# A change to a kernel

A Trainium2 kernel in Tile for eight cores. Each change is traced through the code before it is run; then its result is given, and at the end why.

## The kernel

This version passes the check below. Lines that stand in the diff are not repeated here, as marked.

~~~python
# ... lines 1 to 5 stand in the diff
ACTF = mybir.ActivationFunctionType
ALU = mybir.AluOpType
AX = mybir.AxisListType
EPS = 1e-5
NEG = -3.0e38
def input_shard_spec():
    return {
# ... lines 13 to 37 stand in the diff
        tc.sbuf_pool(name="work", bufs=3) as kp,
        tc.psum_pool(name="ps", bufs=2) as pp,
# ... lines 40 to 359 stand in the diff
~~~

## The check

Each version is built for the chip and then run in the instruction-level simulator with its race detector on. The run must end, and the outputs must be finite and agree with the reference within bounds. A version can fail by a data race, a semaphore race, a deadlock, NaN or inf, wrong values, a read of memory that it has not written, or a refusal by the build. The simulator fills memory that was never written with NaN and refuses most reads of bytes that still belong to an earlier tile. Tile gives a tile its slot at its first write; tiles of one tag take their slots in the order in which the code first writes them, while other ready work may be reordered; a deadlock over slots is found when the kernel is built.

## Change 1, to the kernel above

~~~diff
--- before.py
+++ after.py
@@ -1,5 +1,5 @@
+import ml_dtypes
 import numpy as np
-import concourse.bass as bass
 from concourse import mybir
 F32 = mybir.dt.float32
 BF16 = mybir.dt.bfloat16
@@ -13,25 +13,36 @@
         "x": (("core_a", "core_b", "hbm"), None, None),
         "ctx_1024": (("core_a", "core_b", "hbm"), None, None),
     }
-def _constants():
-    d = np.arange(128)
+def _const_bf16():
     ident = np.eye(128, dtype=np.float32)
-    m4 = (d[:, None] // 4 == np.arange(32)[None, :]).astype(np.float32)
-    mq = ((d[:, None] // 8) % 4 == np.arange(4)[None, :]).astype(np.float32)
-    fold = (d[:, None] % 64 == d[None, :] % 64).astype(np.float32)
-    sel = np.zeros((128, 2), np.float32)
-    for r in range(8):
-        for s in range(2):
-            sel[r * 2 + s, s] = 1.0 / 16.0
     ones_row = np.zeros((128, 128), np.float32)
     ones_row[0] = 1.0
-    return np.concatenate([ident, m4, mq, fold, sel, ones_row], axis=1)
+    return np.concatenate([ident, ones_row], axis=1).astype(ml_dtypes.bfloat16)
+def _const_f32():
+    d = np.arange(128)
+    mq = ((d[:, None] // 8) % 4 == np.arange(4)[None, :]).astype(np.float32)
+    mb = (d[:, None] // 64 == np.arange(2)[None, :]).astype(np.float32)
+    mbr = ((d[:, None] // 32) % 2 == np.arange(2)[None, :]).astype(np.float32)
+    m4 = (d[:, None] // 4 == np.arange(32)[None, :]).astype(np.float32)
+    return np.concatenate([mq, mb, mbr, m4], axis=1)
+def _const_late():
+    d = np.arange(128)
+    fold = (d[:, None] % 64 == d[None, :] % 64).astype(np.float32) / 16.0
+    ident = np.eye(128, dtype=np.float32)
+    one = np.ones((128, 128), np.float32)
+    epsr = np.tile(np.array([[0.0, EPS / 8.0]], np.float32), (128, 8))
+    return np.concatenate([fold, ident, one, epsr], axis=1)
 def kernel(tc, ins, outs):
     nc = tc.nc
     x, ctx, out = ins["x"], ins["ctx_1024"], outs[0]
     groups = [list(range(8))]
-    consts = nc.inline_tensor(_constants(), name="consts")
-    NCST = 128 + 32 + 4 + 128 + 2 + 128
+    d_cb = nc.inline_tensor(_const_bf16(), name="d_cb")
+    d_cf = nc.inline_tensor(_const_f32(), name="d_cf")
+    d_cl = nc.inline_tensor(_const_late(), name="d_cl")
+    PE = nc.tensor
+    isq = 1.0 / float(np.sqrt(np.float32(8.0)))
+    def row(n):
+        return ins[n].rearrange("(o d) -> o d", o=1)
     with (
         tc.sbuf_pool(name="w", bufs=1) as wp,
         tc.sbuf_pool(name="big", bufs=1) as bp,
@@ -40,320 +51,393 @@
     ):
         x_sb = bp.tile([128, 4, 2, 128], BF16, name="x_sb")
         c_sb = bp.tile([128, 8, 128], BF16, name="c_sb")
-        cst = wp.tile([128, NCST], F32, name="cst")
-        wqkvo = wp.tile([128, 4, 128], BF16, name="wqkvo")
+        cb = wp.tile([128, 256], BF16, name="cb")
+        cf = wp.tile([128, 40], F32, name="cf")
+        cl = wp.tile([128, 400], F32, name="cl")
+        wq = [wp.tile([128, 128], BF16, name="w_" + n) for n in "qkvo"]
         wff = wp.tile([128, 128], BF16, name="wff")
         lin = wp.tile([128, 2, 2, 32], BF16, name="lin")
-        rows = wp.tile([16, 128], BF16, name="rows")
-        linb = wp.tile([128, 256], BF16, name="linb")
-        bo_bc = wp.tile([128, 128], BF16, name="bo_bc")
-        fb_bc = wp.tile([128, 128], BF16, name="fb_bc")
-        xv = x.rearrange("(G b) (p tt) d -> G (b p) tt d", G=4, tt=2)
-        cv = ctx.rearrange("(T b) k d -> T (b k) d", b=2)
-        nc.sync.dma_start(out=x_sb[:, :, :, :], in_=xv.rearrange("G p tt d -> p G tt d"))
-        nc.scalar.dma_start(out=c_sb[:, :, :], in_=cv.rearrange("T p d -> p T d"))
-        nc.sync.dma_start(out=cst[:], in_=consts[:, :])
-        for i, n in enumerate(["Wq", "Wk", "Wv", "Wo"]):
-            eng = nc.sync if i % 2 == 0 else nc.scalar
-            eng.dma_start(out=wqkvo[:, i, :], in_=ins["L0_xattn_" + n][:, :])
-        nc.gpsimd.memset(rows[:], 0.0)
-        nc.gpsimd.memset(linb[:], 0.0)
+        rowsA = wp.tile([3, 128], BF16, name="rowsA")
+        rowsB = wp.tile([4, 128], BF16, name="rowsB")
+        lrow = wp.tile([1, 512], BF16, name="lrow")
+        xv = x.rearrange("(G b) (p tt) d -> G (b p) tt d", G=4, tt=2).rearrange("G p tt d -> p G tt d")
+        cv = ctx.rearrange("(T b) k d -> T (b k) d", b=2).rearrange("T p d -> p T d")
+        nc.sync.dma_start(out=x_sb[:, 0:2, :, :], in_=xv[:, 0:2, :, :])
+        nc.scalar.dma_start(out=c_sb[:, 0:4, :], in_=cv[:, 0:4, :])
+        nc.sync.dma_start(out=cb[:], in_=d_cb[:, :])
+        nc.scalar.dma_start(out=wq[1][:], in_=ins["L0_xattn_Wk"][:, :])
+        nc.sync.dma_start(out=wq[0][:], in_=ins["L0_xattn_Wq"][:, :])
+        nc.scalar.dma_start(out=wq[2][:], in_=ins["L0_xattn_Wv"][:, :])
+        nc.sync.dma_start(out=cf[:], in_=d_cf[:, :])
         g = nc.gpsimd
-        for i, n in enumerate(["L0_xattn_bq", "L0_xattn_bk", "L0_xattn_bv"]):
-            g.dma_start(out=rows[i : i + 1, :], in_=ins[n].rearrange("(o d) -> o d", o=1))
+        for i, n in enumerate(["bq", "bk", "bv"]):
+            g.dma_start(out=rowsA[i : i + 1, :], in_=row("L0_xattn_" + n))
+        nc.sync.dma_start(out=x_sb[:, 2:4, :, :], in_=xv[:, 2:4, :, :])
+        nc.sync.dma_start(out=c_sb[:, 4:8, :], in_=cv[:, 4:8, :])
+        nc.sync.dma_start(out=wq[3][:], in_=ins["L0_xattn_Wo"][:, :])
         for i, n in enumerate(["so", "si"]):
-            g.dma_start(
-                out=rows[3 + i : 4 + i, :],
-                in_=ins[f"L0_ffn_{n}_conv_w"].rearrange("(o g) f -> o (g f)", o=1),
-            )
-            for hf in range(2):
-                c0 = hf * 64 + i * 32
-                g.dma_start(out=rows[5:6, c0 : c0 + 32], in_=ins[f"L0_ffn_{n}_gamma"].rearrange("(o d) -> o d", o=1))
-                g.dma_start(out=rows[6:7, c0 : c0 + 32], in_=ins[f"L0_ffn_{n}_beta"].rearrange("(o d) -> o d", o=1))
-                g.dma_start(out=lin[:, hf, i, :], in_=ins[f"L0_ffn_{n}_lin_w"][:, :])
-            g.dma_start(out=linb[0:1, i * 128 : i * 128 + 128], in_=ins[f"L0_ffn_{n}_lin_b"].rearrange("(o d) -> o d", o=1))
+            g.dma_start(out=rowsB[0:1, i * 32 : i * 32 + 32], in_=row(f"L0_ffn_{n}_gamma"))
+            g.dma_start(out=rowsB[1:2, i * 32 : i * 32 + 32], in_=row(f"L0_ffn_{n}_beta"))
+            g.dma_start(out=rowsB[2 + i : 3 + i, :], in_=ins[f"L0_ffn_{n}_conv_w"].rearrange("(o g) f -> o (g f)", o=1))
+        nc.sync.dma_start(out=lrow[:, 384:512], in_=row("L0_xattn_bo"))
+        nc.sync.dma_start(out=cl[:], in_=d_cl[:, :])
         nc.sync.dma_start(out=wff[:], in_=ins["L0_ffn_weight"][:, :])
-        nc.sync.dma_start(out=bo_bc[:], in_=ins["L0_xattn_bo"].rearrange("(o d) -> o d", o=1).broadcast_to([128, 128]))
-        nc.sync.dma_start(out=fb_bc[:], in_=ins["L0_ffn_bias"].rearrange("(o d) -> o d", o=1).broadcast_to([128, 128]))
-        c_id, c_m4, c_mq, c_fold, c_sel, c_ones = (
-            cst[:, 0:128], cst[:, 128:160], cst[:, 160:164], cst[:, 164:292], cst[0:16, 292:294], cst[:, 294:422]
-        )
-        nc.scalar.preload_act_table_set("natural_log_exp_and_others")
-        ident = wp.tile([128, 128], BF16, name="ident")
-        nc.vector.tensor_copy(ident[:], c_id)
-        ones_row = wp.tile([128, 128], BF16, name="ones_row")
-        nc.vector.tensor_copy(ones_row[:], c_ones)
-        wT_ps = pp.tile([128, 4, 128], BF16, name="wT_ps", tag="mm")
-        for i in range(3):
-            nc.tensor.transpose(wT_ps[:, i, :], wqkvo[:, i, :], ident[:])
-        wo_perm = wp.tile([128, 2, 8, 8], BF16, name="wo_perm")
-        nc.gpsimd.tensor_copy(wo_perm[:], wqkvo[:, 3, :].rearrange("o (hp h2 e) -> o h2 hp e", hp=8, h2=2))
-        nc.tensor.transpose(wT_ps[:, 3, :], wo_perm[:].rearrange("o a b c -> o (a b c)"), ident[:])
+        for i, n in enumerate(["so", "si"]):
+            nc.sync.dma_start(out=lin[:, 0, i, :], in_=ins[f"L0_ffn_{n}_lin_w"][:, :])
+            nc.sync.dma_start(out=lrow[:, i * 128 : i * 128 + 128], in_=row(f"L0_ffn_{n}_lin_b"))
+        nc.sync.dma_start(out=lrow[:, 256:384], in_=row("L0_ffn_bias"))
+        ident, ones1 = cb[:, 0:128], cb[0:1, 128:256]
+        c_mq, c_mb, c_mbr, c_m4 = cf[:, 0:4], cf[:, 4:6], cf[:, 6:8], cf[:, 8:40]
+        c_fold, c_idf, c_one1, c_eps = cl[:, 0:128], cl[:, 128:256], cl[0:1, 256:384], cl[0:1, 384:400]
+        nc.scalar.preload_act_table(ACTF.Sqrt)
+        warm = wp.tile([128, 128], BF16, name="warm")
+        nc.vector.memset(warm[:], 0.0)
+        wm_ps = pp.tile([128, 128], F32, name="wm_ps", tag="av", bufs=1)
+        for i in range(30):
+            PE.matmul(wm_ps[:], warm[:], warm[:], start=True, stop=True)
+        epsc = wp.tile([128, 1], F32, name="epsc")
+        nc.vector.memset(epsc[:], EPS)
+        half = wp.tile([128, 2], F32, name="half")
+        nc.vector.memset(half[:], -0.5)
+        st1 = bp.tile([128, 8, 6], F32, name="st1")
+        mv1 = bp.tile([128, 8, 2], F32, name="mv1")
+        rs1 = bp.tile([128, 8], F32, name="rs1")
+        nb1 = bp.tile([128, 8], F32, name="nb1")
+        xn1 = bp.tile([128, 8, 128], BF16, name="xn1")
+        x8 = x_sb[:].rearrange("p a b d -> p (a b) d")
+        def ln1_stats(hf):
+            s = slice(hf * 4, hf * 4 + 4)
+            for i in range(hf * 4, hf * 4 + 4):
+                nc.vector.bn_stats(st1[:, i, :], x8[:, i, :])
+            for i in range(hf * 4, hf * 4 + 4):
+                nc.vector.bn_aggr(mv1[:, i, :], st1[:, i, :])
+            nc.scalar.activation(rs1[:, s], mv1[:, s, 1], ACTF.Sqrt, bias=epsc[:])
+            nc.vector.reciprocal(rs1[:, s], rs1[:, s])
+            nc.vector.scalar_tensor_tensor(nb1[:, s], mv1[:, s, 0], -1.0, rs1[:, s], ALU.mult, ALU.mult)
+        def ln1_apply(hf):
+            for i in range(hf * 4, hf * 4 + 4):
+                if i % 2 == 0:
+                    nc.vector.tensor_scalar(
+                        xn1[:, i, :], x8[:, i, :], mv1[:, i, 0:1], rs1[:, i : i + 1], ALU.subtract, ALU.mult)
+                else:
+                    nc.scalar.activation(
+                        xn1[:, i, :], x8[:, i, :], ACTF.Identity, bias=nb1[:, i : i + 1], scale=rs1[:, i : i + 1])
         wT = wp.tile([128, 4, 128], BF16, name="wT")
-        nc.vector.tensor_copy(wT[:], wT_ps[:])
-        vt_ps = pp.tile([128, 16], BF16, name="vt_ps", tag="mm")
-        nc.tensor.transpose(vt_ps[:], rows[:], ident[0:16, 0:16])
-        cols = wp.tile([128, 16], F32, name="cols")
-        nc.vector.tensor_copy(cols[:], vt_ps[:])
-        lt_ps = pp.tile([128, 128], BF16, name="lt_ps", tag="mm")
-        nc.tensor.transpose(lt_ps[:], lin[:].rearrange("c a b g -> c (a b g)"), ident[:])
-        LIN = wp.tile([128, 2, 256], BF16, name="LIN")
-        nc.gpsimd.memset(LIN[:], 0.0)
-        for hf in range(2):
-            for br in range(2):
-                p0 = hf * 64 + br * 32
-                nc.vector.tensor_copy(LIN[p0 : p0 + 32, hf, br * 128 : br * 128 + 128], lt_ps[p0 : p0 + 32, :])
-        cmat = wp.tile([128, 2, 32], BF16, name="cmat")
-        for br in range(2):
-            nc.vector.tensor_scalar(cmat[:, br, :], c_m4, cols[:, 3 + br : 4 + br], None, ALU.mult)
-        bvp = wp.tile([128, 2, 8, 8], BF16, name="bvp")
-        bv_b = wp.tile([128, 128], BF16, name="bv_b")
-        wov_ps = pp.tile([128, 128], F32, name="wov_ps", tag="mm")
-        woT = wp.tile([128, 128], BF16, name="woT")
-        woT_ps = pp.tile([128, 128], BF16, name="woT_ps", tag="mm")
-        nc.tensor.transpose(woT_ps[:], wqkvo[:, 3, :], ident[:])
-        nc.vector.tensor_copy(woT[:], woT_ps[:])
-        nc.gpsimd.memset(bv_b[:], 1.0)
-        nc.gpsimd.tensor_scalar(bv_b[:], bv_b[:], cols[:, 2:3], None, ALU.mult)
-        nc.tensor.matmul(wov_ps[:], bv_b[:], woT[:], start=True, stop=True)
-        bo2 = wp.tile([128, 128], F32, name="bo2")
-        nc.vector.tensor_add(bo2[:], wov_ps[:], bo_bc[:])
+        def wtr(i):
+            t = pp.tile([128, 128], BF16, name="wT_ps", tag="mm")
+            PE.transpose(t[:], wq[i][:], ident)
+            nc.vector.tensor_copy(wT[:, i, :], t[:])
         ctxT = bp.tile([128, 8, 128], BF16, name="ctxT")
-        for hf in range(2):
+        kT = bp.tile([128, 1024], BF16, name="kT")
+        vall = bp.tile([128, 8, 16, 2, 9], BF16, name="vall")
+        for b2 in range(2):
+            nc.gpsimd.tensor_copy(
+                vall[:, :, :, b2, 8].rearrange("p a b -> p (a b)"), c_mb[:, b2 : b2 + 1].broadcast_to([128, 128]))
+        def ctx_tr(hf):
             t_ps = pp.tile([128, 4, 128], BF16, name="t_ps", tag="mm")
             for i in range(4):
-                nc.tensor.transpose(t_ps[:, i, :], c_sb[:, hf * 4 + i, :], ident[:])
-            nc.scalar.copy(ctxT[:, hf * 4 : hf * 4 + 4, :], t_ps[:])
-        kT = bp.tile([128, 1024], BF16, name="kT")
-        vall = bp.tile([128, 8, 16, 2, 9], BF16, name="vall")
-        nc.gpsimd.memset(vall[:].rearrange("p a b c d -> p (a b c d)"), 0.0)
-        for b2 in range(2):
-            nc.gpsimd.memset(vall[b2 * 64 : b2 * 64 + 64, :, :, b2, 8:9], 1.0)
-        for hf in range(2):
-            k_ps = pp.tile([128, 512], F32, name="k_ps", tag="mm")
-            nc.tensor.matmul(k_ps[:], wT[:, 1, :], ctxT[:, hf * 4 : hf * 4 + 4, :], start=True, stop=True)
-            nc.vector.tensor_scalar(kT[:, hf * 512 : hf * 512 + 512], k_ps[:], cols[:, 1:2], None, ALU.add)
-        for hf in range(2):
-            v_ps = pp.tile([128, 4, 128], F32, name="v_ps", tag="mm")
+                PE.transpose(t_ps[:, i, :], c_sb[:, hf * 4 + i, :], ident)
+            nc.vector.tensor_copy(ctxT[:, hf * 4 : hf * 4 + 4, :], t_ps[:])
+        def k_proj(hf):
+            k_ps = pp.tile([128, 512], F32, name="k_ps", tag="sc")
+            PE.matmul(k_ps[:], wT[:, 1, :], ctxT[:, hf * 4 : hf * 4 + 4, :], start=True, stop=True)
+            nc.scalar.activation(kT[:, hf * 512 : hf * 512 + 512], k_ps[:], ACTF.Identity, bias=colsA[:, 1:2])
+        def v_proj(hf):
+            v_ps = pp.tile([128, 4, 128], F32, name="v_ps", tag="sc")
             for i in range(4):
-                nc.tensor.matmul(v_ps[:, i, :], ctxT[:, hf * 4 + i, :], wT[:, 2, :], start=True, stop=True)
+                PE.matmul(v_ps[:, i, :], ctxT[:, hf * 4 + i, :], wT[:, 2, :], start=True, stop=True)
             for b2 in range(2):
-                ps = slice(b2 * 64, b2 * 64 + 64)
-                nc.vector.tensor_copy(
-                    vall[ps, hf * 4 : hf * 4 + 4, :, b2, 0:8],
-                    v_ps[ps, :, :].rearrange("p t (h e) -> p t h e", e=8),
-                )
-        def layernorm(src, dst, ntile, nm):
-            st = kp.tile([128, ntile, 6], F32, name="st_" + nm, tag="st")
-            mv = kp.tile([128, ntile, 2], F32, name="mv_" + nm, tag="mv")
-            rs = kp.tile([128, ntile], F32, name="rs_" + nm, tag="rs")
-            for i in range(ntile):
-                nc.vector.bn_stats(st[:, i, :], src(i))
-            for i in range(ntile):
-                nc.vector.bn_aggr(mv[:, i, :], st[:, i, :])
-            nc.vector.tensor_scalar(rs[:], mv[:, :, 1], EPS, None, ALU.add)
-            nc.scalar.activation(rs[:], rs[:], ACTF.Ln)
-            nc.scalar.activation(rs[:], rs[:], ACTF.Exp, scale=-0.5)
-            for i in range(ntile):
-                nc.vector.tensor_scalar(dst(i), src(i), mv[:, i, 0:1], rs[:, i : i + 1], ALU.subtract, ALU.mult)
-        xn1 = bp.tile([128, 4, 2, 128], BF16, name="xn1")
-        xnT = bp.tile([128, 4, 128, 2], BF16, name="xnT")
+                nc.scalar.activation(
+                    vall[:, hf * 4 : hf * 4 + 4, :, b2, 0:8],
+                    v_ps[:].rearrange("p t (h e) -> p t h e", e=8), ACTF.Copy, scale=c_mb[:, b2 : b2 + 1])
+        xnT = bp.tile([128, 8, 128], BF16, name="xnT")
         qT = bp.tile([128, 1024], BF16, name="qT")
         qbd = bp.tile([128, 4, 1024], BF16, name="qbd")
-        xb = bp.tile([128, 4, 2, 128], F32, name="xb")
-        for hf in range(2):
-            layernorm(
-                lambda i: x_sb[:, hf * 2 + i // 2, i % 2, :],
-                lambda i: xn1[:, hf * 2 + i // 2, i % 2, :],
-                4, "ln1",
-            )
-            t_ps = pp.tile([128, 2, 2, 128], BF16, name="xt_ps", tag="mm")
+        def q_proj(hf):
+            t_ps = pp.tile([128, 4, 128], BF16, name="xt_ps", tag="mm")
             for i in range(4):
-                nc.tensor.transpose(t_ps[:, i // 2, i % 2, :], xn1[:, hf * 2 + i // 2, i % 2, :], ident[:])
-            nc.scalar.copy(xnT[:, hf * 2 : hf * 2 + 2, :, :].rearrange("d g p t -> d g t p"), t_ps[:])
-            q_ps = pp.tile([128, 512], F32, name="q_ps", tag="mm")
-            nc.tensor.matmul(
-                q_ps[:], wT[:, 0, :], xnT[:, hf * 2 : hf * 2 + 2, :, :].rearrange("d g p t -> d (g p t)"),
-                start=True, stop=True,
-            )
+                PE.transpose(t_ps[:, i, :], xn1[:, hf * 4 + i, :], ident)
+            nc.vector.tensor_copy(xnT[:, hf * 4 : hf * 4 + 4, :], t_ps[:])
+            q_ps = pp.tile([128, 512], F32, name="q_ps", tag="sc")
+            for G2 in range(2):
+                PE.matmul(
+                    q_ps[:, G2 * 256 : G2 * 256 + 256], wT[:, 0, :],
+                    xnT[:, hf * 4 + G2 * 2 : hf * 4 + G2 * 2 + 2, :].rearrange("d t p -> d p t"),
+                    start=True, stop=True)
             cs = slice(hf * 512, hf * 512 + 512)
-            nc.vector.tensor_scalar(qT[:, cs], q_ps[:], cols[:, 0:1], None, ALU.add)
+            nc.scalar.activation(qT[:, cs], q_ps[:], ACTF.Identity, bias=colsA[:, 0:1])
             for j in range(4):
                 nc.vector.tensor_scalar(qbd[:, j, cs], qT[:, cs], c_mq[:, j : j + 1], None, ALU.mult)
-        for G in range(4):
-            nc.gpsimd.tensor_tensor(
-                xb[:, G, :, :], x_sb[:, G, :, :], bo2[:].unsqueeze(1).broadcast_to([128, 2, 128]), ALU.add
-            )
-        oT = bp.tile([128, 4, 128, 2], BF16, name="oT")
+        colsA = wp.tile([128, 3], F32, name="colsA")
+        ln1_stats(0)
+        wtr(1)
+        ctx_tr(0)
+        wtr(0)
+        ca_ps = pp.tile([128, 3], BF16, name="ca_ps", tag="mm")
+        PE.transpose(ca_ps[:], rowsA[:], ident[0:3, 0:3])
+        nc.vector.tensor_copy(colsA[:], ca_ps[:])
+        ln1_apply(0)
+        k_proj(0)
+        q_proj(0)
+        wtr(2)
+        ln1_stats(1)
+        nc.scalar.preload_act_table(ACTF.Exp)
+        oT = bp.tile([128, 4, 256], BF16, name="oT")
         x1 = bp.tile([128, 4, 2, 128], F32, name="x1")
-        xn2 = bp.tile([128, 4, 2, 128], BF16, name="xn2")
+        fx = bp.tile([128, 4, 2, 2, 128], BF16, name="fx")
         xn2T = bp.tile([128, 4, 2, 128], BF16, name="xn2T")
-        x1b = bp.tile([128, 4, 2, 128], F32, name="x1b")
         xc_ps = pp.tile([128, 512], F32, name="xc_ps", tag="xc", bufs=1)
         bst = bp.tile([128, 2, 6], F32, name="bst")
-        isq = 1.0 / float(np.sqrt(np.float32(8.0)))
-        for G in range(4):
-            av = pp.tile([128, 2, 2, 8, 9], F32, name="av", tag="av", bufs=1)
-            for gp in range(2):
-                sc = pp.tile([128, 2, 512], F32, name="sc", tag="sc")
-                for gi in range(2):
-                    gq = gp * 2 + gi
-                    pr = slice(gq * 32, gq * 32 + 32)
-                    for T2 in range(2):
-                        for b2 in range(2):
-                            c0 = G * 256 + T2 * 128 + b2 * 64
-                            nc.tensor.matmul(
-                                sc[b2 * 64 : b2 * 64 + 64, gi, T2 * 256 : T2 * 256 + 256],
-                                kT[pr, c0 : c0 + 64],
-                                qbd[pr, :, c0 : c0 + 64],
-                                start=True, stop=True,
-                                tile_position=(gq * 32, b2 * 64),
-                            )
-                pt = kp.tile([128, 2, 2, 4, 64], BF16, name="pt", tag="pt")
-                nc.scalar.activation(
-                    pt[:].rearrange("p a b c d -> p (a b c d)"), sc[:].rearrange("p a b -> p (a b)"), ACTF.Exp, scale=isq
-                )
-                for gi in range(2):
-                    for T2 in range(2):
-                        for j in range(4):
-                            h = (gp * 2 + gi) * 4 + j
-                            h2, hp = h % 2, h // 2
-                            nc.tensor.matmul(
-                                av[h2 * 64 : h2 * 64 + 64, T2, :, hp, :],
-                                pt[:, gi, T2, j, :],
-                                vall[:, G * 2 + T2, h, :, :],
-                                start=True, stop=True,
-                                tile_position=(0, h2 * 64),
-                            )
+        cmat = wp.tile([128, 2, 32], BF16, name="cmat")
+        S = {}
+        def scores(G, gp):
+            sc = pp.tile([128, 2, 512], F32, name="sc", tag="sc")
+            for gi in range(2):
+                gq = gp + 2 * gi
+                pr = slice(gq * 32, gq * 32 + 32)
+                for T2 in range(2):
+                    for b2 in range(2):
+                        c0 = G * 256 + T2 * 128 + b2 * 64
+                        PE.matmul(
+                            sc[b2 * 64 : b2 * 64 + 64, gi, T2 * 256 : T2 * 256 + 256],
+                            kT[pr, c0 : c0 + 64], qbd[pr, :, c0 : c0 + 64],
+                            start=True, stop=True, tile_position=(gq * 32, b2 * 64))
+            pt = kp.tile([128, 2, 2, 4, 64], BF16, name="pt", tag="pt")
+            nc.scalar.activation(
+                pt[:].rearrange("p a b c d -> p (a b c d)"), sc[:].rearrange("p a b -> p (a b)"), ACTF.Exp, scale=isq)
+            S["pt", G, gp] = pt
+        def avmm(G, gp):
+            if gp == 0:
+                S["av", G] = pp.tile([128, 2, 2, 8, 9], F32, name="av", tag="av", bufs=1)
+            av, pt = S["av", G], S["pt", G, gp]
+            for T2 in range(2):
+                for j in range(4):
+                    for gi in range(2):
+                        h = (gp + 2 * gi) * 4 + j
+                        PE.matmul(
+                            av[gi * 64 : gi * 64 + 64, T2, :, gp * 4 + j, :], pt[:, gi, T2, j, :],
+                            vall[:, G * 2 + T2, h, :, :], start=True, stop=True, tile_position=(0, gi * 64))
+        def post1(G):
+            av = S["av", G]
             rl = kp.tile([128, 32], F32, name="rl", tag="rl")
             o = kp.tile([128, 2, 2, 8, 8], BF16, name="o", tag="o")
             avv = av[:].rearrange("p a b c e -> p (a b c) e")
             nc.vector.reciprocal(rl[:], avv[:, :, 8])
             nc.vector.tensor_tensor(
                 o[:].rearrange("p a b c e -> p (a b c) e"), avv[:, :, 0:8],
-                rl[:].unsqueeze(2).broadcast_to([128, 32, 8]), ALU.mult,
-            )
+                rl[:].unsqueeze(2).broadcast_to([128, 32, 8]), ALU.mult)
+            wo_ps = pp.tile([128, 2, 128], F32, name="wo_ps", tag="mm")
+            S["wo", G] = wo_ps
             oT_ps = pp.tile([128, 256], F32, name="oT_ps", tag="mm")
             for T2 in range(2):
                 for b2 in range(2):
                     for h2 in range(2):
                         c0 = T2 * 128 + b2 * 64
-                        nc.tensor.matmul(
+                        PE.matmul(
                             oT_ps[h2 * 64 : h2 * 64 + 64, c0 : c0 + 64],
-                            o[:, T2, b2, :, :].rearrange("p a b -> p (a b)"),
-                            ident[:, h2 * 64 : h2 * 64 + 64],
-                            start=True, stop=True,
-                            tile_position=(0, h2 * 64),
-                        )
-            nc.vector.tensor_copy(oT[:, G, :, :], oT_ps[:].rearrange("p (a b) -> p a b", b=2))
-            wo_ps = pp.tile([128, 2, 128], F32, name="wo_ps", tag="mm")
+                            o[:, T2, b2, :, :].rearrange("p a b -> p (a b)"), ident[:, h2 * 64 : h2 * 64 + 64],
+                            start=True, stop=True, tile_position=(0, h2 * 64))
+            nc.vector.tensor_scalar(oT[:, G, :], oT_ps[:], colsA[:, 2:3], None, ALU.add)
             for tt in range(2):
-                nc.tensor.matmul(wo_ps[:, tt, :], oT[:, G, :, tt], wT[:, 3, :], start=True, stop=True)
-            nc.vector.tensor_add(x1[:, G, :, :], wo_ps[:], xb[:, G, :, :])
-            layernorm(lambda i: x1[:, G, i, :], lambda i: xn2[:, G, i, :], 2, "ln2")
+                PE.matmul(wo_ps[:, tt, :], ident, x_sb[:, G, tt, :], start=True, stop=False)
+                PE.matmul(wo_ps[:, tt, :], ones1, lrow[:, 384:512], start=False, stop=False)
+                PE.matmul(
+                    wo_ps[:, tt, :], oT[:, G, :].rearrange("p (a b) -> p a b", b=2)[:, :, tt], wT[:, 3, :],
+                    start=False, stop=True)
+        def post2(G):
+            wo_ps = S["wo", G]
+            st = kp.tile([128, 2, 6], F32, name="st2", tag="st2")
+            mv = kp.tile([128, 2, 2], F32, name="mv2", tag="mv2")
+            ve = kp.tile([128, 2], F32, name="ve2", tag="ve2")
+            rs = kp.tile([128, 2], F32, name="rs2", tag="rs2")
+            nb = kp.tile([128, 2], F32, name="nb2", tag="nb2")
+            for i in range(2):
+                nc.vector.bn_stats(st[:, i, :], wo_ps[:, i, :])
+            for i in range(2):
+                nc.vector.bn_aggr(mv[:, i, :], st[:, i, :])
+            nc.vector.tensor_scalar(ve[:], mv[:, :, 1], EPS, None, ALU.add)
+            nc.gpsimd.tensor_tensor(rs[:], ve[:], half[:], ALU.pow)
+            nc.vector.scalar_tensor_tensor(nb[:], mv[:, :, 0], -1.0, rs[:], ALU.mult, ALU.mult)
+            for i in range(2):
+                nc.scalar.activation(
+                    fx[:, G, i, 1, :], wo_ps[:, i, :], ACTF.Identity, bias=nb[:, i : i + 1], scale=rs[:, i : i + 1])
+            nc.scalar.copy(x1[:, G, :, :], wo_ps[:])
+        def post3(G):
             t_ps = pp.tile([128, 2, 128], BF16, name="x2t_ps", tag="mm")
             for tt in range(2):
-                nc.tensor.transpose(t_ps[:, tt, :], xn2[:, G, tt, :], ident[:])
+                PE.transpose(t_ps[:, tt, :], fx[:, G, tt, 1, :], ident)
             nc.vector.tensor_copy(xn2T[:, G, :, :], t_ps[:])
             hf = G // 2
             hs = slice(hf * 64, hf * 64 + 64)
             cs = slice((G % 2) * 256, (G % 2) * 256 + 256)
-            nc.tensor.matmul(
+            PE.matmul(
                 xc_ps[hs, cs], cmat[:].rearrange("p a b -> p (a b)"), xn2T[:, G, :, :].rearrange("p a b -> p (a b)"),
-                start=True, stop=True, tile_position=(0, hf * 64),
-            )
+                start=True, stop=True, tile_position=(0, hf * 64))
             nc.vector.bn_stats(bst[hs, G % 2, :], xc_ps[hs, cs])
-            nc.gpsimd.tensor_tensor(
-                x1b[:, G, :, :], x1[:, G, :, :], fb_bc[:].unsqueeze(1).broadcast_to([128, 2, 128]), ALU.add
-            )
+        scores(0, 0)
+        ln1_apply(1)
+        v_proj(0)
+        scores(0, 1)
+        q_proj(1)
+        ctx_tr(1)
+        wtr(3)
+        avmm(0, 0)
+        k_proj(1)
+        scores(1, 0)
+        avmm(0, 1)
+        v_proj(1)
+        scores(1, 1)
+        post1(0)
+        nc.vector.tensor_copy(rowsB[0:2, 64:128], rowsB[0:2, 0:64])
+        cb_ps = pp.tile([128, 4], BF16, name="cb_ps", tag="mm")
+        PE.transpose(cb_ps[:], rowsB[:], ident[0:4, 0:4])
+        colsB = wp.tile([128, 4], F32, name="colsB")
+        nc.vector.tensor_copy(colsB[:], cb_ps[:])
+        for br in range(2):
+            nc.vector.tensor_scalar(cmat[:, br, :], c_m4, colsB[:, 2 + br : 3 + br], None, ALU.mult)
+        avmm(1, 0)
+        post2(0)
+        scores(2, 0)
+        avmm(1, 1)
+        post1(1)
+        scores(2, 1)
+        post3(0)
+        post2(1)
+        avmm(2, 0)
+        scores(3, 0)
+        avmm(2, 1)
+        post1(2)
+        scores(3, 1)
+        post3(1)
+        post2(2)
+        avmm(3, 0)
+        avmm(3, 1)
+        post1(3)
+        post3(2)
+        post2(3)
+        post3(3)
         bmv = kp.tile([128, 2], F32, name="bmv", tag="bmv")
         nc.vector.bn_aggr(bmv[:], bst[:].rearrange("p a b -> p (a b)"))
-        pay = kp.tile([128, 2], F32, name="pay", tag="pay")
-        nc.vector.tensor_copy(pay[:, 0:1], bmv[:, 0:1])
+        pay = wp.tile([128, 2], F32, name="pay")
+        nc.scalar.mul(pay[:, 0:1], bmv[:, 0:1], -1.0)
         nc.vector.scalar_tensor_tensor(pay[:, 1:2], bmv[:, 0:1], bmv[:, 0:1], bmv[:, 1:2], ALU.mult, ALU.add)
-        f_ps = pp.tile([2, 128], F32, name="f_ps", tag="mm")
-        nc.tensor.matmul(f_ps[:], pay[:], c_fold, start=True, stop=True)
-        mine = kp.tile([2, 128], F32, name="mine", tag="mine")
-        nc.vector.tensor_copy(mine[:], f_ps[:])
-        every = kp.tile([16, 128], F32, name="every", tag="every")
+        every = wp.tile([128, 8, 2], F32, name="every")
         with tc.collective(replica_groups=groups, shared_outs=[every[:]], sems=1) as cc:
             (recv,) = cc.sems
-            inc = cc.remote_dma_broadcast_einops(every[:], mine[:], remote_sem=recv, repeat="R p f -> S (R p) f")
+            inc = cc.remote_dma_broadcast_einops(every[:], pay[:], remote_sem=recv, repeat="R p f -> S p R f")
             cc.wait_inc(recv, inc, acquire=[every[:]])
-        full = bp.tile([128, 4, 2, 128], F32, name="full")
+        nc.scalar.preload_act_table(ACTF.Gelu)
         for G in range(4):
             fu_ps = pp.tile([128, 2, 128], F32, name="fu_ps", tag="mm")
             for tt in range(2):
-                nc.tensor.matmul(fu_ps[:, tt, :], xn2T[:, G, tt, :], wff[:], start=True, stop=True)
-            nc.scalar.copy(full[:, G, :, :], fu_ps[:])
-        nc.scalar.preload_act_table(ACTF.Gelu)
-        s_ps = pp.tile([128, 2], F32, name="s_ps", tag="mm")
-        nc.tensor.matmul(s_ps[:], every[:], c_sel, start=True, stop=True)
+                PE.matmul(fu_ps[:, tt, :], xn2T[:, G, tt, :], wff[:], start=True, stop=True)
+            if G % 2 == 0:
+                nc.scalar.copy(fx[:, G, :, 0, :], fu_ps[:])
+            else:
+                nc.vector.tensor_copy(fx[:, G, :, 0, :], fu_ps[:])
+        nc.gpsimd.tensor_copy(lin[:, 1, :, :], lin[:, 0, :, :])
+        lt_ps = pp.tile([128, 128], BF16, name="lt_ps", tag="mm")
+        PE.transpose(lt_ps[:], lin[:].rearrange("c a b g -> c (a b g)"), ident)
+        LIN = wp.tile([128, 2, 128], BF16, name="LIN")
+        for br in range(2):
+            nc.vector.tensor_scalar(LIN[:, br, :], lt_ps[:], c_mbr[:, br : br + 1], None, ALU.mult)
+        s_ps = pp.tile([128, 8, 2], F32, name="s_ps", tag="av", bufs=1)
+        s2 = s_ps[:].rearrange("p a b -> p (a b)")
+        PE.matmul(s2, c_one1, c_eps, start=True, stop=False)
+        PE.matmul(s2, c_fold, every[:].rearrange("p a b -> p (a b)"), start=False, stop=True)
         sm = kp.tile([128, 2], F32, name="sm", tag="sm")
-        nc.vector.tensor_copy(sm[:], s_ps[:])
+        nc.vector.tensor_reduce(sm[:], s_ps[:].rearrange("p r s -> p s r"), axis=AX.X, op=ALU.add)
         vv = kp.tile([128, 1], F32, name="vv", tag="vv")
         nc.vector.scalar_tensor_tensor(vv[:], sm[:, 0:1], sm[:, 0:1], sm[:, 1:2], ALU.mult, ALU.subtract)
-        nc.vector.tensor_scalar(vv[:], vv[:], -1.0, 0.0, ALU.mult, ALU.max)
-        nc.vector.tensor_scalar(vv[:], vv[:], EPS, None, ALU.add)
-        half = wp.tile([128, 1], F32, name="half")
-        nc.gpsimd.memset(half[:], -0.5)
+        nc.vector.tensor_scalar(vv[:], vv[:], -1.0, EPS, ALU.mult, ALU.max)
         rstd = kp.tile([128, 1], F32, name="rstd", tag="rstd")
-        nc.gpsimd.tensor_tensor(rstd[:], vv[:], half[:], ALU.pow)
+        nc.gpsimd.tensor_tensor(rstd[:], vv[:], half[:, 0:1], ALU.pow)
         scl = kp.tile([128, 1], F32, name="scl", tag="scl")
-        nc.vector.tensor_tensor(scl[:], rstd[:], cols[:, 5:6], ALU.mult)
+        nc.vector.tensor_tensor(scl[:], rstd[:], colsB[:, 0:1], ALU.mult)
         shf = kp.tile([128, 1], F32, name="shf", tag="shf")
-        nc.vector.tensor_tensor(shf[:], sm[:, 0:1], scl[:], ALU.mult)
-        nc.vector.tensor_tensor(shf[:], cols[:, 6:7], shf[:], ALU.subtract)
+        nc.vector.scalar_tensor_tensor(shf[:], scl[:], sm[:, 0:1], colsB[:, 1:2], ALU.mult, ALU.add)
         xa = bp.tile([128, 512], BF16, name="xa")
-        nc.scalar.activation(xa[:], xc_ps[:], ACTF.Gelu, bias=shf[:], scale=scl[:])
+        for cs in (slice(0, 128), slice(128, 512)):
+            nc.scalar.activation(xa[:, cs], xc_ps[:, cs], ACTF.Gelu, bias=shf[:], scale=scl[:])
         y = bp.tile([128, 4, 2, 128], BF16, name="y")
         gath = bp.tile([128, 4, 8, 256], BF16, name="gath")
         ov = out.rearrange("(R G b) (p t) d -> G (b p) R (t d)", R=8, G=4, t=2)
-        for G in range(4):
-            lg = pp.tile([128, 2, 256], F32, name="lg", tag="sc")
-            hf = G // 2
-            for tt in range(2):
-                c0 = (G % 2) * 256 + tt * 128
-                nc.tensor.matmul(lg[:, tt, :], xa[:, c0 : c0 + 128], LIN[:, hf, :], start=True, stop=False)
-                nc.tensor.matmul(lg[:, tt, :], ones_row[:], linb[:], start=False, stop=True)
-            for tt in range(2):
-                mx = kp.tile([128, 2, 32], F32, name="mx", tag="mx")
-                nm = kp.tile([128, 2], F32, name="nm", tag="nm")
-                ll = kp.tile([128, 2], F32, name="ll", tag="ll")
-                e = kp.tile([128, 2, 128], F32, name="e", tag="e")
-                for br in range(2):
-                    src = lg[:, tt, br * 128 : br * 128 + 128]
-                    wk = kp.tile([128, 128], F32, name="wk", tag="wk", bufs=4)
-                    nc.vector.max(mx[:, br, 0:8], src)
-                    nc.gpsimd.tensor_scalar(nm[:, br : br + 1], mx[:, br, 0:1], -1.0, None, ALU.mult)
-                    nc.scalar.activation(e[:, br, :], src, ACTF.Exp, bias=nm[:, br : br + 1], accum_out=ll[:, br : br + 1])
-                    nc.vector.match_replace(wk[:], mx[:, br, 0:8], src, NEG)
-                    for r in range(1, 4):
-                        nc.vector.max(mx[:, br, r * 8 : r * 8 + 8], wk[:])
-                        if r < 3:
-                            nc.vector.match_replace(wk[:], mx[:, br, r * 8 : r * 8 + 8], wk[:], NEG)
-                nc.vector.reciprocal(ll[:], ll[:])
-                ef = kp.tile([128, 2, 128], F32, name="ef", tag="ef")
-                nc.gpsimd.tensor_tensor(ef[:, 0, :], e[:, 0, :], full[:, G, tt, :], ALU.mult)
-                nc.gpsimd.tensor_tensor(ef[:, 1, :], e[:, 1, :], xn2[:, G, tt, :], ALU.mult)
-                ob = kp.tile([128, 128], F32, name="ob", tag="ob")
-                xs = kp.tile([128, 128], BF16, name="xs", tag="xs")
-                nc.vector.scalar_tensor_tensor(
-                    xs[:], lg[:, tt, 128:256], mx[:, 1, 31:32], ef[:, 1, :], ALU.is_ge, ALU.mult)
-                nc.vector.scalar_tensor_tensor(
-                    ob[:], lg[:, tt, 0:128], mx[:, 0, 31:32], ef[:, 0, :], ALU.is_ge, ALU.mult)
-                xt_ps = pp.tile([128, 128], BF16, name="xst_ps", tag="mm")
-                nc.tensor.transpose(xt_ps[:], xs[:], ident[:])
-                xsT = kp.tile([128, 128], BF16, name="xsT", tag="xsT")
-                nc.scalar.copy(xsT[:], xt_ps[:])
-                in_ps = pp.tile([128, 128], F32, name="in_ps", tag="mm")
-                nc.tensor.matmul(in_ps[:], xsT[:], wff[:], start=True, stop=True)
-                t2 = kp.tile([128, 128], F32, name="t2", tag="t2")
-                nc.vector.scalar_tensor_tensor(t2[:], ob[:], ll[:, 0:1], x1b[:, G, tt, :], ALU.mult, ALU.add)
-                nc.vector.scalar_tensor_tensor(y[:, G, tt, :], in_ps[:], ll[:, 1:2], t2[:], ALU.mult, ALU.add)
-            with tc.collective(replica_groups=groups, shared_outs=[gath[:, G, :, :]], sems=1) as cc:
-                (recv,) = cc.sems
-                inc = cc.remote_dma_broadcast_einops(
-                    gath[:, G, :, :], y[:, G, :, :].rearrange("p a b -> p (a b)"), remote_sem=recv, repeat="R p f -> S p R f")
-                cc.wait_inc(recv, inc, acquire=[gath[:, G, :, :]])
-            nc.sync.dma_start(out=ov[G], in_=gath[:, G, :, :])
+        lgs = bp.tile([128, 8, 2, 128], F32, name="lgs")
+        def logits(t):
+            hf = t // 4
+            c0 = (t % 4) * 128
+            lg = pp.tile([128, 256], F32, name="lg", tag="sc")
+            PE.matmul(lg[:], ones1, lrow[:, 0:256], start=True, stop=False)
+            PE.matmul(
+                lg[:], xa[hf * 64 : hf * 64 + 64, c0 : c0 + 128],
+                LIN[hf * 64 : hf * 64 + 64, :, :].rearrange("p a b -> p (a b)"),
+                start=False, stop=True, tile_position=(hf * 64, 0))
+            dst = lgs[:, t, :, :].rearrange("p a b -> p (a b)")
+            if t == 0:
+                nc.vector.tensor_copy(dst, lg[:])
+            else:
+                nc.scalar.copy(dst, lg[:])
+        def topk(t, last):
+            G, tt = t // 2, t % 2
+            mx = kp.tile([128, 2, 32], F32, name="mx", tag="mx")
+            nm = kp.tile([128, 2], F32, name="nm", tag="nm")
+            ll = kp.tile([128, 2], F32, name="ll", tag="ll")
+            rl = kp.tile([128, 2], F32, name="rl2", tag="rl2")
+            e = kp.tile([128, 2, 128], F32, name="e", tag="e")
+            wk = [kp.tile([128, 128], F32, name="wk", tag="wk", bufs=6) for _ in range(2)]
+            for r in range(4):
+                for br in (1, 0):
+                    src = lgs[:, t, br, :] if r == 0 else wk[br][:]
+                    nc.vector.max(mx[:, br, r * 8 : r * 8 + 8], src)
+                if r == 0:
+                    nc.vector.tensor_scalar(nm[:], mx[:, :, 0], -1.0, None, ALU.mult)
+                    for br in (1, 0):
+                        nc.scalar.activation(
+                            e[:, br, :], lgs[:, t, br, :], ACTF.Exp, bias=nm[:, br : br + 1],
+                            accum_out=ll[:, br : br + 1])
+                if r == 2:
+                    nc.vector.reciprocal(rl[:], ll[:])
+                    for br in (1, 0):
+                        nc.scalar.mul(e[:, br, :], e[:, br, :], rl[:, br : br + 1])
+                    ef = kp.tile([128, 2, 128], F32, name="ef", tag="ef")
+                    nc.gpsimd.tensor_tensor(ef[:], e[:], fx[:, G, tt, :, :], ALU.mult)
+                if r < 3:
+                    for br in (1, 0):
+                        src = lgs[:, t, br, :] if r == 0 else wk[br][:]
+                        nc.vector.match_replace(wk[br][:], mx[:, br, r * 8 : r * 8 + 8], src, NEG)
+            gm = kp.tile([128, 2, 128], BF16, name="gm", tag="gm")
+            if last:
+                for br in (1, 0):
+                    nc.vector.scalar_tensor_tensor(
+                        gm[:, br, :], lgs[:, t, br, :], mx[:, br, 31:32], ef[:, br, :], ALU.is_ge, ALU.mult)
+            else:
+                mk = kp.tile([128, 2, 128], F32, name="mk", tag="mk")
+                for br in (1, 0):
+                    nc.gpsimd.tensor_scalar(mk[:, br, :], lgs[:, t, br, :], mx[:, br, 31:32], None, ALU.is_ge)
+                nc.gpsimd.tensor_tensor(gm[:], mk[:], ef[:], ALU.mult)
+            y_ps = pp.tile([128, 128], F32, name="y_ps", tag="mm")
+            xt_ps = pp.tile([128, 128], BF16, name="xst_ps", tag="mm")
+            PE.matmul(y_ps[:], c_idf, x1[:, G, tt, :], start=True, stop=False)
+            PE.matmul(y_ps[:], ones1, lrow[:, 256:384], start=False, stop=False)
+            PE.transpose(xt_ps[:], gm[:, 1, :], ident)
+            PE.matmul(y_ps[:], ident, gm[:, 0, :], start=False, stop=False)
+            xsT = kp.tile([128, 128], BF16, name="xsT", tag="xsT")
+            nc.scalar.copy(xsT[:], xt_ps[:])
+            PE.matmul(y_ps[:], xsT[:], wff[:], start=False, stop=True)
+            nc.scalar.copy(y[:, G, tt, :], y_ps[:])
+        order = list(range(8))
+        logits(0)
+        logits(1)
+        for n, t in enumerate(order):
+            if n + 2 < 8:
+                logits(order[n + 2])
+            topk(t, n >= 7)
+            if t % 2 == 1:
+                G = t // 2
+                with tc.collective(replica_groups=groups, shared_outs=[gath[:, G, :, :]], sems=1) as cc:
+                    (recv,) = cc.sems
+                    inc = cc.remote_dma_broadcast_einops(
+                        gath[:, G, :, :], y[:, G, :, :].rearrange("p a b -> p (a b)"), remote_sem=recv,
+                        repeat="R p f -> S p R f")
+                    cc.wait_inc(recv, inc, acquire=[gath[:, G, :, :]])
+                nc.sync.dma_start(out=ov[G], in_=gath[:, G, :, :])
~~~

### Trace

1. The diff in order.
 - Imports: `bass` dropped, `ml_dtypes` added. Constants split into `d_cb` [128,256] bf16, `d_cf` [128,40], `d_cl` [128,400].
 - Loads: `wq` is four tiles; `rowsA` [3,128], `rowsB` [4,128] and `lrow` [1,512] are new; several loads move to sync.
 - Warm-up matmuls go into `wm_ps` (tag "av"). LN1 uses Sqrt plus reciprocal.
 - K, V and Q projections move to tag "sc", and `vall` is masked by `c_mb`.
 - Attention is cut into `scores`, `avmm`, `post1`, `post2`, `post3`, with heads reassigned. Residual and biases accumulate in `wo_ps`.
 - The BN payload becomes `pay` [128,2] broadcast into `every` [128,8,2], with EPS added through `c_eps`.
 - `LIN`, `logits`, `topk` and the `y_ps` accumulation are rewritten.

2. Constants and names. Widths: 4+2+2+32 = 40 for `cf`; 128+128+128+16 = 400 for `cl`; 128+128 = 256 for `cb`. The slices 0:4, 4:6, 6:8, 8:40 and 0:128, 128:256, 256:384, 384:400 fit these. No printed line still says `bass.`. `colsA` is named inside closures, but `colsA = wp.tile(...)` precedes the first call. These names all have writers.

3. PSUM banks. "mm" has 2 slots of at most 1 KiB, so 2 banks. "sc" has 2 slots of [128,2,512] F32, 4 KiB each, so 4 banks. "av" has 1 slot (288*4 = 1152 B) and "xc" 1 bank. The total is 8 of 8, which fits exactly.

4. Can "mm" deadlock, since `wo_ps` lives from `post1(G)` to `post2(G)`? First writes run `oT_ps(0)`, `wo_ps(0)`, `cb_ps`. The last takes the slot of `oT_ps(0)`, freed by the `tensor_scalar` into `oT`. `post2(0)` then frees `wo_ps(0)`. Middle trip: `oT_ps(1)`, `wo_ps(1)`, `x2t_ps(0)`, then `post2(1)`. Last: `oT_ps(3)`, `wo_ps(3)`, `x2t_ps(2)`, `post2(3)`, `x2t_ps(3)`. Only one tile is ever held while another passes through. In `topk`, `y_ps` and `xst_ps` take both slots, and `xsT` frees the second without needing a third. No cycle.

5. "av" and "pt". `avmm(1,0)` first-writes av(1) after `post1(0)` has traced its reads of av(0); `s_ps` follows av(3). For "pt" (3 slots), scores run 00, 01, [avmm 00], 10, [avmm 01], 11. The fourth pt, 11, takes the slot freed by avmm 00. The pattern continues to 31, which closes it.

6. Head mapping. In `avmm`, `h = (gp + 2 * gi) * 4 + j` goes to partition half gi, position `gp * 4 + j`. For gp=1, gi=1, j=3: h=15, half 1, position 7, so h = 8*gi + position. `oT` row is h*8+e in natural order, so the plain transpose `wT[:, 3, :]` is right, and the removed `wo_perm` has no remaining reader. Adding `colsA[:, 2:3]` (bv) after normalisation is valid because the softmax weights sum to 1.

7. `vall` lost its memset. Is every byte written? Columns 0:8 for both b2 are written on all 128 partitions by the ACT Copy scaled by `c_mb`, and column 8 by gpsimd from `c_mb`. `v_proj(0)` writes tiles 0..3 before `avmm(0,0)`, and `v_proj(1)` writes 4..7 before `avmm(2,0)`. The wrong half becomes zero through the mask.

8. Order of the halves. `scores(0,..)` and `scores(1,..)` read columns 0..511 from `k_proj(0)` and `q_proj(0)`. `scores(2,0)` reads 512 onward, after `q_proj(1)` and `k_proj(1)`. The xnT view "d t p -> d p t" gives column p*2+t, and oT `[:, :, tt]` undoes that. Rows agree with `x_sb`.

9. `rowsB` transposes [4,128] whole. Gamma and beta fill rows 0 and 1, columns 0:64; the vector copy fills 64:128; rows 2 and 3 receive `conv_w`. All bytes are written. `ca_ps` is a bf16 transpose with an odd count of 3. The Trainium skill's PSUM page says that an odd count zeroes the half-word after the last element. That byte pair is in the unused rest of the bank, so values are unaffected; whether a builder check objects is not shown.

10. BN numbers. `pay` holds -mean and mean²+var. `c_fold` carries 1/16: two halves times eight cores. `c_eps` adds EPS/8 to each of eight second-moment columns, so `sm[:,1]` = E2+EPS. Then `vv` = mean² - E2 - EPS, times -1, max EPS, positive. `shf = scl * (-mean) + beta` matches the old form. `every` sits in a bufs=1 pool, with no earlier tenant for a remote core to overwrite, and `cc.wait_inc(..., acquire=[every[:]])` comes before the fold.

11. PSUM groups. `wo_ps` finishes tt=0 before the start of tt=1 clears the bits, so the first sum is kept. `y_ps` has its start at `c_idf`; the transpose between goes to another tile, hence another bank. `xc_ps` matmuls are single-shot. `scores` gives row tile gq = gp+2*gi the bank gi alone, so no two row tiles share a bank there.

12. `logits` for t=4..7: `ones1` has K=1 at partition 0, then `xa[64:128]` at `tile_position=(64, 0)` goes into the same `lg` bank. Is that a collision of different row tiles? The PSUM page measures the error for different row tiles "of one tiling mode". Here one tile spans 64 rows and the other is a K=1 matmul whose tile size the code does not set, so the measured condition is not plainly met. The TensorE page says MATMULs start and complete in program order, so accumulation order holds. For t=0..3 the row ranges overlap. This remains a doubt rather than a finding.

13. `topk` values. `ef` is e/ll times `fx`, with fx[...,0,:] = full and fx[...,1,:] = xn2, written in the FFN loop and `post2`. `gm` applies the `is_ge` mask, and `y_ps` sums x1, bias, gm0 and gm1 through `wff`. That equals the old `y` with bf16 rounding on `full` and `gm`. `lgs` is filled two tiles ahead by `logits`. wk has 6 slots at 2 per tile.

14. Engine legality. GpSimd operands (`c_mb`, `ve`, `lin`, `vv`, `e`, `fx`, `lgs`, `mk` among them) are all SBUF. VectorE takes at most one PSUM tensor input per instruction.

15. Weighing. Slots, masks, head order and BN algebra close on printed lines. The riskiest new access is the `lg` accumulation from rows 0 and 64 into one bank, closed by in-order matmuls and by the tiling-mode limit on the measured collision. The odd transpose and the moved loads are lesser doubts about the build. The forecast is a pass.

Verdict before the run: it passes the check (chance of passing: 66 in 100).

### Result

The version passed the check.

## Why change 1 passed

A near version produced NaN or inf:

~~~text
concourse.bass_interp.WorkerFailure: Worker process crashed during simulation: 1 (exit code 1), 2 (exit code 1), 3 (exit code 1), 4 (exit code 1), 5 (exit code 1), 7 (exit code 1), 8 (exit code 1)
Worker 1 raised bass_rust.NonfiniteError: ca_ps_223 has 128 nan elements, 25%
(The other workers' errors are in this exception's `raised`, and on stderr.)
~~~

From that version to this one:

~~~diff
--- before.py
+++ after.py
@@ -58,5 +58,5 @@
         wff = wp.tile([128, 128], BF16, name="wff")
         lin = wp.tile([128, 2, 2, 32], BF16, name="lin")
-        rowsA = wp.tile([4, 128], BF16, name="rowsA")
+        rowsA = wp.tile([3, 128], BF16, name="rowsA")
         rowsB = wp.tile([4, 128], BF16, name="rowsB")
         lrow = wp.tile([1, 512], BF16, name="lrow")
@@ -169,11 +169,11 @@
             for j in range(4):
                 nc.vector.tensor_scalar(qbd[:, j, cs], qT[:, cs], c_mq[:, j : j + 1], None, ALU.mult)
-        colsA = wp.tile([128, 4], F32, name="colsA")
+        colsA = wp.tile([128, 3], F32, name="colsA")
         ln1_stats(0)
         wtr(1)
         ctx_tr(0)
         wtr(0)
-        ca_ps = pp.tile([128, 4], BF16, name="ca_ps", tag="mm")
-        PE.transpose(ca_ps[:], rowsA[:], ident[0:4, 0:4])
+        ca_ps = pp.tile([128, 3], BF16, name="ca_ps", tag="mm")
+        PE.transpose(ca_ps[:], rowsA[:], ident[0:3, 0:3])
         nc.vector.tensor_copy(colsA[:], ca_ps[:])
         ln1_apply(0)
~~~

The place where the near version broke is the transpose of the bias rows. In the passing version `rowsA = wp.tile([3, 128], BF16, name="rowsA")` has exactly as many partitions as the loop over `["bq", "bk", "bv"]` fills, one row per DMA. `PE.transpose(ca_ps[:], rowsA[:], ident[0:3, 0:3])` therefore reads written bytes alone.

In the near version the tile had 4 rows and the transpose took `ident[0:4, 0:4]`, while three rows were loaded. The removed kernel had `nc.gpsimd.memset(rows[:], 0.0)`; the new code has no such memset. Row 3 kept the simulator's NaN fill, and the transpose carried it into one column of `ca_ps`. That is 128 of 128*4 = 512 elements, the message's "128 nan elements, 25%", under the same name `ca_ps`.

The rule comes from the check's statement that unwritten memory is filled with NaN, and from the message. `rowsB` keeps 4 rows, and all are written: gamma, beta and two `conv_w` rows, with `nc.vector.tensor_copy(rowsB[0:2, 64:128], rowsB[0:2, 0:64])` filling the upper columns of the first two before `cb_ps`.

The trace in hindsight. The forecast was right. Step 9 came closest: it checked every `rowsB` row and the odd count of 3, but did not say that the three bias loads fill `rowsA`, the line that decides the near version.

Step 5 holds: with 3 slots and the order 00, 01, 10, 11, the fourth "pt" takes the slot that avmm 00 freed. It did not run out "The pattern continues to 31"; run out, each "pt" from 20 to 31 comes after the avmm of the "pt" three before it. Step 3's total recounts to 2+4+1+1 = 8.

The pass settles the odd-count build doubt of step 9 and the load doubt of step 14, and in the simulator step 12's `lg` doubt; on a chip step 12 is not run. Step 14 rested on unprinted DRAM dtypes.

To carry over. When a memset over a staging tile is removed, match the tile's partition count to the rows its loads write before a whole-tile transpose reads it.
